# A change to a kernel

A Trainium2 kernel in raw Bass. Each change is traced through the code before it is run; then its result is given, and at the end why.

## The inputs

From the reference program:

~~~python
kernel_name = 'mk_hybrid_d1_jaxref_r8_d302f4'
~~~

The reference program's inputs, by name, type and shape:

~~~text
L0_attn_a_hidden_states: float32 [4, 256, 256]
L0_attn_a_in_proj_w: float32 [1344, 256]
L0_attn_a_conv_w: float32 [768, 4]
L0_attn_a_conv_b: float32 [768]
L0_attn_a_dt_bias: float32 [64]
L0_attn_a_A_log: float32 [64]
L0_attn_a_D: float32 [64]
L0_attn_a_norm_w: float32 [512]
L0_attn_a_out_proj_w: float32 [256, 512]
L0_attn_b_wq: float32 [256, 256]
L0_attn_b_wk: float32 [64, 256]
L0_attn_b_wv: float32 [64, 256]
L0_attn_b_wo: float32 [256, 256]
L0_ffn_router_w: float32 [8, 256]
L0_ffn_gate_up_proj: float32 [8, 256, 1024]
L0_ffn_down_proj: float32 [8, 512, 256]
L0_ffn_shared_gate_w: float32 [256, 512]
L0_ffn_shared_up_w: float32 [256, 512]
L0_ffn_shared_down_w: float32 [512, 256]
~~~

## The kernel

This version passes the check below. Parts that the changes do not touch are left out, as marked.

~~~python
from contextlib import ExitStack
import concourse.bass as bass
from concourse import mybir
from concourse.alu_op_type import AluOpType as ALU
F32 = mybir.dt.float32
BF16 = mybir.dt.bfloat16
I32 = mybir.dt.int32
U32 = mybir.dt.uint32
ACT = mybir.ActivationFunctionType
AX = mybir.AxisListType
P = 128
B, L, D = 4, 256, 256
TOK = B * L
NT = TOK // P
KD = D // P
EPS = 1e-5
E, FI = 8, 512
KF = FI // P
SHARED = E
NR = NT + E - 1
NJ = NT + NR
class Steps:
    def __init__(self):
        self.n = 0
    def step(self):
        self.n += 1
        return 1
def ffn_stage(nc, x, W, tag, load_behind=None, out=None):
    with ExitStack() as ctx:
        def sb(name, shape, dt=F32):
            return ctx.enter_context(nc.sbuf_tensor(tag + name, shape, dt))
        def ps(name, shape, dt=F32):
            return ctx.enter_context(nc.psum_tensor(tag + name, shape, dt))
        def sem(name):
            return ctx.enter_context(nc.semaphore(tag + name))
        C = W["consts"]
        meanvar = W["meanvar"]
        rstd = sb("rstd", [P, NT])
        vareps = sb("vareps", [P, NT])
        xn = sb("xn", [P, NT, D])
        xscaled = sb("xscaled", [P, NT, D])
        xnT = sb("xnT", [P, KD, TOK])
        logitT = sb("logitT", [E, TOK])
        logit = sb("logit", [P, NT, E])
        top = sb("top", [P, NT])
        score = sb("score", [P, NT])
        tmp = sb("tmp", [P, E * E])
        first = sb("first", [P, NT])
        onehot = sb("onehot", [P, NT, E])
        before = sb("before", [P, NT + 1, E])
        counts = sb("counts", [P, NT, E])
        tiles_of = sb("tiles_of", [P, E])
        tile_end = sb("tile_end", [P, E])
        base = sb("base", [P, E])
        rank = sb("rank", [P, NT, E])
        slotf = sb("slotf", [P, NT])
        slot = sb("slot", [P, NT], U32)
        expf = sb("expf", [1, NR])
        expert = sb("expert", [1, NR], I32)
        cmp = sb("cmp", [1, NR, E])
        xg = [sb(f"xg{i}", [P, D]) for i in range(2)]
# ... lines 62 to 67 left out
        gu = [ps(f"gu{i}", [P, 2 * FI]) for i in range(2)]
        pt = ps("pt", [P, KF * P])
        pd = [ps(f"pd{i}", [P, 512]) for i in range(2)]
        px = ps("px", [P, 512])
        dve_done = sem("dve_done")
        var_ready = sem("var_ready")
# ... lines 74 to 77 left out
        logitT_in_psum = sem("logitT_in_psum")
        logitT_ready = sem("logitT_ready")
        logit_in_psum = sem("logit_in_psum")
        top_ready = sem("top_ready")
        score_ready = sem("score_ready")
        onehot_ready = sem("onehot_ready")
        ranks_in_psum = sem("ranks_in_psum")
        route_ready = sem("route_ready")
        scattered = sem("scattered")
        gathered = [sem(f"gathered{t}") for t in range(NT)]
        xg_loaded = [sem(f"xg_loaded{i}") for i in range(2)]
        xgT_in_psum = sem("xgT_in_psum")
        xgT_ready = sem("xgT_ready")
# ... lines 91 to 97 left out
        x_ready = sem("x_ready")
# ... lines 99 to 101 left out
        slots_y = W["slots_y"]
        block = ctx.enter_context(nc.Block())
        LOOP = range(NT + 4, NJ - 1)
        ORDER = ([("shared", t) for t in range(5)] + [("routed", r) for r in range(12)] + [("shared", 5)]
                 + [("routed", r) for r in range(12, NR)] + [("shared", t) for t in range(6, NT)])
        STEP_OF = {tile: j for j, tile in enumerate(ORDER)}
        LOOP = range(10, 16)
        def routed(s):
            return ORDER[s][1] if 0 <= s < NJ and ORDER[s][0] == "routed" else None
        def steps(eng, step):
            for j in range(0, LOOP.start):
                step(j, j)
            with eng.Fori(0, len(LOOP) // 2) as i:
                for u in range(2):
                    step(2 * i + (LOOP.start + u), LOOP.start + u)
            for j in range(LOOP.stop, NJ + 2):
                step(j, j)
        @block.sync
        def _(sp):
            def load(r):
                sp.dma_start(xg[r % 2][:, :], slots_x[r * P:(r + 1) * P, :]).then_inc(xg_loaded[r % 2], 16)
            if load_behind:
                load_behind(sp)
            sp.wait_ge(scattered, 16 * NT)
            for r in range(2):
                load(r)
            for r in range(NR + 3):
                if r + 2 < NR:
                    sp.wait_ge(xgT_in_psum, r + 1)
                    load(r + 2)
                if r >= 3:
                    q = r - 3
                    sp.wait_ge(y_taken, STEP_OF["routed", q] + 1)
                    sp.dma_start(slots_y[q * P:(q + 1) * P, :], yout[q % 2][:, :]).then_inc(y_stored[q % 2], 16)
            if out is not None:
                for t in range(NT):
                    sp.wait_ge(x_ready, t + 1)
                    sp.dma_start(out[:, t, :], x[:, t, :]).then_inc(stored, 16)
                sp.wait_ge(stored, 16 * NT)
        @block.gpsimd
        def _(pool):
            pool.wait_ge(var_ready, 1)
            pool.tensor_tensor(rstd[:, :], vareps[:, :], C["minus_half"], ALU.pow).then_inc(rstd_ready, 1)
            for t in range(NT):
                pool.wait_ge(route_ready, 2 + t)
                pool.indirect_dma_start(out=slots_x, out_offset=bass.IndirectOffsetOnAxis(ap=slot[:, t:t + 1], axis=0),
                                        in_=xscaled[:, t, :], in_offset=None).then_inc(scattered, 16)
            pool.wait_ge(y_stored[0], 16 * ((NR + 1) // 2))
            pool.wait_ge(y_stored[1], 16 * (NR // 2))
            for t in range(NT):
                pool.indirect_dma_start(out=yback[:, t, :], out_offset=None, in_=slots_y,
                                        in_offset=bass.IndirectOffsetOnAxis(ap=slot[:, t:t + 1], axis=0)).then_inc(gathered[t], 16)
        @block.vector
        def _(dve):
            own = Steps()
            dve.tensor_scalar(vareps[:, :], meanvar[:, :, 1], EPS, None, ALU.add).then_inc(var_ready, 1)
            dve.wait_ge(rstd_ready, 1)
            for t in range(NT):
                dve.tensor_scalar(xn[:, t, :], x[:, t, :], meanvar[:, t, 0:1], rstd[:, t:t + 1],
                                  ALU.subtract, ALU.mult).then_inc(xn_ready, 1)
            dve.wait_ge(logitT_in_psum, 1)
            dve.tensor_copy(logitT[:, :], gu[1][0:E, :]).then_inc(logitT_ready, 1)
            dve.wait_ge(logit_in_psum, 1)
            dve.tensor_copy(logit[:, :, :], px[:, 0:NT * E].rearrange("p (t e) -> p t e", e=E)).then_inc(dve_done, own.step())
            dve.wait_ge(dve_done, own.n)
            dve.tensor_reduce(top[:, :], logit[:, :, :], AX.X, ALU.max).then_inc(top_ready, 1)
# ... lines 168 to 170 left out
            dve.wait_ge(dve_done, own.n)
            dve.tensor_tensor(t3, onehot[:, :, :], C["weigh"], ALU.mult).then_inc(dve_done, own.step())
            dve.wait_ge(dve_done, own.n)
            dve.tensor_reduce(first[:, :], t3, AX.X, ALU.max).then_inc(dve_done, own.step())
            dve.wait_ge(dve_done, own.n)
            dve.tensor_tensor(onehot[:, :, :], t3, first[:, :].unsqueeze(2).broadcast_to([P, NT, E]), ALU.is_equal).then_inc(onehot_ready, 1)
            dve.wait_ge(onehot_ready, 1)
            dve.wait_ge(ranks_in_psum, 1)
            pr = pd[0]
            dve.tensor_copy(rank[:, :, :], pr[:, 0:NT * E].rearrange("p (t e) -> p t e", e=E)).then_inc(dve_done, own.step())
            dve.tensor_copy(counts[:, :, :], pr[:, NT * E:2 * NT * E].rearrange("p (t e) -> p t e", e=E)).then_inc(dve_done, own.step())
            dve.memset(before[:, 0, :], 0.0).then_inc(dve_done, own.step())
            for t in range(NT):
                dve.wait_ge(dve_done, own.n)
                dve.tensor_tensor(before[:, t + 1, :], before[:, t, :], counts[:, t, :], ALU.add).then_inc(dve_done, own.step())
            dve.wait_ge(dve_done, own.n)
            dve.tensor_tensor(t3, before[:, NT, :].unsqueeze(2).broadcast_to([P, E, NT]), C["steps"], ALU.is_gt).then_inc(dve_done, own.step())
            dve.wait_ge(dve_done, own.n)
            dve.tensor_reduce(tiles_of[:, :], t3, AX.X, ALU.add).then_inc(dve_done, own.step())
            dve.wait_ge(dve_done, own.n)
            dve.tensor_tensor(t3, tiles_of[:, :].unsqueeze(1).broadcast_to([P, E, E]), C["upto"], ALU.mult).then_inc(dve_done, own.step())
            dve.wait_ge(dve_done, own.n)
            dve.tensor_reduce(tile_end[:, :], t3, AX.X, ALU.add).then_inc(dve_done, own.step())
            dve.wait_ge(dve_done, own.n)
            dve.tensor_tensor(base[:, :], tile_end[:, :], tiles_of[:, :], ALU.subtract).then_inc(dve_done, own.step())
            dve.tensor_tensor(rank[:, :, :], rank[:, :, :], before[:, 0:NT, :], ALU.add).then_inc(dve_done, own.step())
            dve.tensor_tensor(cmp[:, :, :], tile_end[0:1, :].unsqueeze(1).broadcast_to([1, NR, E]), C["tile_no"], ALU.is_le).then_inc(dve_done, own.step())
            dve.wait_ge(dve_done, own.n)
            dve.scalar_tensor_tensor(t3, base[:, :].unsqueeze(1).broadcast_to([P, NT, E]), float(P), rank[:, :, :], ALU.mult, ALU.add).then_inc(dve_done, own.step())
            dve.tensor_reduce(expf[:, :], cmp[:, :, :], AX.X, ALU.add).then_inc(dve_done, own.step())
            dve.wait_ge(dve_done, own.n)
            dve.tensor_tensor(rank[:, :, :], t3, onehot[:, :, :], ALU.mult).then_inc(dve_done, own.step())
            dve.tensor_copy(expert[:, :], expf[:, :]).then_inc(dve_done, own.step())
            dve.wait_ge(dve_done, own.n)
            dve.tensor_reduce(slotf[:, :], rank[:, :, :], AX.X, ALU.add).then_inc(dve_done, own.step())
            dve.wait_ge(dve_done, own.n)
            dve.tensor_copy(slot[:, :], slotf[:, :]).then_inc(route_ready, 1)
            dve.wait_ge(score_ready, 1)
            for t in range(NT):
                dve.tensor_scalar(xscaled[:, t, :], xn[:, t, :], score[:, t:t + 1], None, ALU.mult).then_inc(route_ready, 1)
            def step(j, s):
                u = s % 2
                r1 = routed(s + 1)
                if r1 is not None:
                    dve.wait_ge(xgT_in_psum, j + (r1 + 1 - s))
                    dve.wait_ge(gu_ready, j)
                    dve.tensor_copy(xgT[r1 % 2][:, :, :], px[:, 0:D].rearrange("p (k n) -> p k n", k=KD)).then_inc(xgT_ready, 1)
                if s < NJ:
                    dve.wait_ge(silu_ready, j + 1)
                    if s >= 2:
                        dve.wait_ge(hT_in_psum, j - 1)
                    dve.tensor_tensor(h[u][:, :], sg[u][:, :], gu[u][:, FI:], ALU.mult).then_inc(h_ready, 1)
                if s >= 2:
                    dve.wait_ge(y_in_psum, j - 1)
                    r = routed(s - 2)
                    if r is None:
                        t = ORDER[s - 2][1]
                        dve.tensor_tensor(x[:, t, :], x[:, t, :], pd[u][:, 0:D], ALU.add).then_inc(y_taken, 1)
                    else:
                        if r >= 2:
                            dve.wait_ge(y_stored[r % 2], 8 * (j + (r - s - r % 2)))
                        dve.tensor_copy(yout[r % 2][:, :], pd[u][:, 0:D]).then_inc(y_taken, 1)
            steps(dve, step)
            dve.wait_ge(y_taken, NJ)
            for t in range(NT):
                dve.wait_ge(gathered[t], 16)
                dve.tensor_tensor(x[:, t, :], x[:, t, :], yback[:, t, :], ALU.add).then_inc(x_ready, 1)
        @block.scalar
        def _(act):
            for g in range(NT // 2):
                act.wait_ge(xnT_in_psum, g + 1)
                act.activation(xnT[:, :, 2 * g * P:2 * (g + 1) * P], gu[0][:, (g % 2) * 512:(g % 2) * 512 + 512].rearrange("p (k n) -> p k n", k=KD),
                               ACT.Copy).then_inc(xnT_ready, 1)
            act.wait_ge(top_ready, 1)
            act.activation(score[:, :], top[:, :], ACT.Sigmoid).then_inc(score_ready, 1)
            def step(j, s):
                u = s % 2
                if s < NJ:
                    act.wait_ge(gu_ready, j + 1)
                    if s >= 2:
                        act.wait_ge(h_ready, j - 1)
                    act.activation(sg[u][:, :], gu[u][:, 0:FI], ACT.Silu).then_inc(silu_ready, 1)
                if 1 <= s <= NJ:
                    act.wait_ge(hT_in_psum, j)
                    if s >= 3:
                        act.wait_ge(y_in_psum, j - 2)
                    act.activation(hT[(u + 1) % 2][:, :, :], pt[:, :].rearrange("p (k n) -> p k n", k=KF), ACT.Copy).then_inc(hT_ready, 1)
            steps(act, step)
        @block.tensor
        def _(pe):
# ... lines 261 to 276 left out
            def logits_to_tokens():
                pe.wait_ge(logitT_ready, 1)
                for t in range(NT):
                    mm = pe.transpose(px[:, t * E:(t + 1) * E], logitT[:, t * P:(t + 1) * P], ident[0:E, 0:E])
                mm.then_inc(logit_in_psum, 1)
            def ranks():
                pe.wait_ge(onehot_ready, 1)
                oh = onehot[:, :, :].rearrange("p t e -> p (t e)")
                pe.matmul(pd[0][:, 0:NT * E], C["below"], oh, start=True, stop=True)
                pe.matmul(pd[0][:, NT * E:2 * NT * E], C["ones"], oh, start=True, stop=True).then_inc(ranks_in_psum, 1)
            def gate_up(u, lhsT, e):
                for half in range(2):
                    cols = slice(half * FI, (half + 1) * FI)
                    for k in range(KD):
                        rhs = W["gate_up"][:, bass.ds(e, 1), k, cols].rearrange("p a n -> p (a n)")
                        mm = pe.matmul(gu[u][:, cols], lhsT(k), rhs, start=(k == 0), stop=(k == KD - 1))
                mm.then_inc(gu_ready, 1)
            def down(u, e):
                for k in range(KF):
                    rhs = W["down"][:, bass.ds(e, 1), k, :].rearrange("p a n -> p (a n)")
                    mm = pe.matmul(pd[u][:, 0:D], hT[u][:, k, :], rhs, start=(k == 0), stop=(k == KF - 1))
                mm.then_inc(y_in_psum, 1)
            def with_expert(r, may_be_unused, work, bank, done):
                e = pe.value_load(expert[0:1, bass.ds(r, 1)], min_val=0, max_val=E)
                if not may_be_unused:
                    work(e)
                    return
                with pe.If(e < E):
                    work(e)
                with pe.If(e > E - 1):
                    pe.matmul(bank[:, 0:E], ident, ident[:, 0:E], start=True, stop=True).then_inc(done, 1)
            def step(j, s):
                u = s % 2
                if s < NJ:
                    r = routed(s)
                    if s >= 2:
                        pe.wait_ge(h_ready, j - 1)
                    if r is None:
                        t = ORDER[s][1]
                        gate_up(u, lambda k: xnT[:, k, t * P:(t + 1) * P], SHARED)
                    else:
                        pe.wait_ge(xgT_ready, j + (r + 1 - s))
                        if r == 0:
                            pe.wait_ge(W["late_loads"][1], 32)
                        may_be_unused = r >= NT or s in LOOP and routed(LOOP.stop - 1) >= NT
                        with_expert(j + (r - s), may_be_unused, lambda e: gate_up(u, lambda k: xgT[r % 2][:, k, :], e), gu[u], gu_ready)
                if s == 0:
                    logits_to_tokens()
                if s == 1:
                    ranks()
                if s >= 2:
                    r = routed(s - 2)
                    pe.wait_ge(hT_ready, j - 1)
                    if s == 2:
                        pe.wait_ge(W["late_loads"][0], 16)
                    if s >= 4:
                        pe.wait_ge(y_taken, j - 3)
                    if r is None:
                        down(u, SHARED)
                    else:
                        may_be_unused = r >= NT or s in LOOP and routed(LOOP.stop - 3) >= NT
                        with_expert(j + (r - s), may_be_unused, lambda e: down(u, e), pd[u], y_in_psum)
                if 1 <= s <= NJ:
                    pe.wait_ge(h_ready, j)
                    for k in range(KF):
                        mm = pe.transpose(pt[:, k * P:(k + 1) * P], h[(u + 1) % 2][:, k * P:(k + 1) * P], ident)
                    mm.then_inc(hT_in_psum, 1)
                r1 = routed(s + 1)
                if r1 is not None:
                    pe.wait_ge(xg_loaded[r1 % 2], 8 * (j + (r1 + 2 - s - r1 % 2)))
                    if r1 >= 1:
                        pe.wait_ge(xgT_ready, j + (r1 - s))
                    for k in range(KD):
                        mm = pe.transpose(px[:, k * P:(k + 1) * P], xg[r1 % 2][:, k * P:(k + 1) * P], ident)
                    mm.then_inc(xgT_in_psum, 1)
            steps(pe, step)
H, HKV, HD = 32, 8, 8
G, HALF, REP = HKV // 2, 2, H // HKV
TS = L // P
ROWS = 64
TYPES = 6
QKV = (H + 2 * HKV) * HD
QK = (H + HKV) * HD
def attention_stage(nc, x, W, tag):
    with ExitStack() as ctx:
        def sb(name, shape, dt=F32):
            return ctx.enter_context(nc.sbuf_tensor(tag + name, shape, dt))
        def ps(name, shape, dt=F32):
            return ctx.enter_context(nc.psum_tensor(tag + name, shape, dt))
        def sem(name):
            return ctx.enter_context(nc.semaphore(tag + name))
        C = W["consts"]
        SB, FB, LAG = 3, 3, 2
        stats = sb("stats", [P, TS, 6])
        meanvar = sb("meanvar", [P, TS, 2])
        rstd = sb("rstd", [P, TS])
        vareps = sb("vareps", [P, TS])
        xn = sb("xn", [P, TS, D])
# ... lines 375 to 383 left out
        V = [sb(f"V{i}", [P, TS, HKV, 32]) for i in range(3)]
        top = sb("top", [P, TS, H])
# ... lines 386 to 397 left out
        dve_done = sem("dve_done")
        blank = sem("blank")
        var_ready = sem("var_ready")
# ... lines 401 to 420 left out
        x_ready = sem("x_ready")
        BLOCKS = [(tt, kv, sbk) for tt in range(TS) for kv in range(HKV) for sbk in range(tt + 1)]
        NU = len(BLOCKS)
        ENDS = {b * NU + last + LAG: (HKV // 4) * TS * b + q for b in range(B)
                for q, last in enumerate(n for n, (tt, kv, sbk) in enumerate(BLOCKS) if kv % 4 == 3 and sbk == tt)}
        SLOTS = range(-1, B * NU + LAG + 4)
        SEQ = []
        def pieces(kind, b, t, who, slots_of_parts):
            SEQ.extend((kind, b, t, m, who, g) for m, g in enumerate(slots_of_parts))
        for nb in range(B):
            def at(*slots, first=None, second=None, third=None):
                if nb == 0:
                    return first or [-1] * len(slots)
                own = {1: second, 2: third}.get(nb) or slots
                return [(nb - 1) * NU + g for g in own]
            def rate(first, count, each):
                return [first + m // each for m in range(count)]
            pieces("xnT", nb, 0, "act", at(-2, second=[6]))
# ... lines 439 to 451 left out
        GO = {g: [n for n, f in enumerate(SEQ) if f[5] == g] for g in SLOTS}
        NORM_AT = {-1: [1], **{(b - 1) * NU - 3: [b] for b in range(2, B)}}
        LATE_STATS = {(B - 1) * NU + 13 + t: t for t in range(NT - TS)}
        LATE_STATS.update({max(e for e, q in ENDS.items() if q == 2 * t + 1) + 3: t for t in range(NT - TS, NT)})
        def take_no(n):
            who = SEQ[n][4]
            return taken[who], sum(f[4] == who for f in SEQ[:n + 1])
        def place(*piece):
            return next(n for n, f in enumerate(SEQ) if f[:4] == piece)
        block = ctx.enter_context(nc.Block())
        @block.gpsimd
        def _(pool):
            for b in range(B):
                pool.wait_ge(var_ready, b + 1)
                pool.tensor_tensor(rstd[:, :], vareps[:, :], C["minus_half"][:, 0:TS], ALU.pow).then_inc(rstd_ready, 1)
                if b == 0:
                    for i in range(3):
                        if i < 2:
                            pool.memset(kz[i][:, :, :, :], 0.0).then_inc(blank, 1)
                        pool.memset(V[i][:, :, :, HD + 1:], 0.0).then_inc(blank, 1)
        @block.vector
        def _(dve):
            own = Steps()
            def normalise(b):
                for q in range(TS):
                    dve.bn_stats(stats[:, q, :], x[:, TS * b + q, :]).then_inc(dve_done, own.step())
                dve.wait_ge(dve_done, own.n)
                for q in range(TS):
                    dve.bn_aggr(meanvar[:, q, :], stats[:, q, :]).then_inc(dve_done, own.step())
                dve.wait_ge(dve_done, own.n)
                dve.tensor_scalar(vareps[:, :], meanvar[:, :, 1], EPS, None, ALU.add).then_inc(var_ready, 1)
                dve.wait_ge(rstd_ready, b + 1)
                if b >= 1:
                    dve.wait_ge(front_in_psum, place("xnT", b - 1, 1, 0) + 1)
                for q in range(TS):
                    dve.tensor_scalar(xn[:, q, :], x[:, TS * b + q, :], meanvar[:, q, 0:1], rstd[:, q:q + 1],
                                      ALU.subtract, ALU.mult).then_inc(xn_ready, 1)
            normalise(0)
            dve.tensor_copy(identb[:, :], C["ident"]).then_inc(tables_ready, 1)
            dve.tensor_copy(hide[:, :, :], C["hide"].unsqueeze(1).broadcast_to([P, HALF, P])).then_inc(tables_ready, 1)
            dve.memset(qs[:, :, :, TYPES * HD:], 0.0).then_inc(tables_ready, 1)
# ... lines 493 to 497 left out
            def front(n):
# ... lines 499 to 504 left out
                if kind == "qkv":
# ... lines 506 to 508 left out
                    rb = ropeB[:, :].rearrange("p (h j) -> p h j", j=2)
                    dve.tensor_tensor(ropeA[:, :], src[:, 0:QK], cosT, ALU.mult).then_inc(dve_done, own.step())
                    dve.tensor_tensor(rb[:, :, 0], qk[:, :, 1], sn[:, :, 0], ALU.mult).then_inc(dve_done, own.step())
                    dve.tensor_tensor(rb[:, :, 1], qk[:, :, 0], sn[:, :, 1], ALU.mult).then_inc(dve_done, own.step())
                    if b >= 3:
                        dve.wait_ge(pv_done, (b - 2) * NU)
                    dve.wait_ge(dve_done, own.n)
                    dve.tensor_copy(V[b % 3][:, t, :, 0:HD], src[:, QK:QKV].rearrange("p (h d) -> p h d", d=HD)).then_inc(tk, 1)
                    dve.tensor_tensor(ropeA[:, :], ropeA[:, :], ropeB[:, :], ALU.add).then_inc(dve_done, own.step())
                    dve.wait_ge(dve_done, own.n)
                    if TS * b + t >= 1:
# ... lines 520 to 540 left out
                if (kind == "max0" and m == G * REP // 2 - 1) or (kind == "max1" and m == G * REP - 1):
                    at = TYPES * HD
                    dve.wait_ge(tk, no)
                    dve.tensor_scalar(qs[:, t, :, at], top[:, t, :], -1.0, None, ALU.mult).then_inc(dve_done, own.step())
                    dve.wait_ge(dve_done, own.n)
                    dve.scalar_tensor_tensor(rest[:, :], top[:, t, :], -1.0, qs[:, t, :, at], ALU.mult, ALU.subtract).then_inc(dve_done, own.step())
# ... lines 547 to 585 left out
        def _(act):
            def copy_q1(n):
                kind, b, t = SEQ[n][:3]
                if kind == "qkv":
                    act.wait_ge(parts_ready, TS * b + t + 1)
                    if b >= 1:
                        act.wait_ge(front_in_psum, place("qTb", b - 1, t, 1) + 1)
                    q1 = parts[:, 0, 0:H * HD].rearrange("p (h d) -> p h d", d=HD).unsqueeze(2).broadcast_to([P, H, 3, HD])
                    act.activation(qs[:, t, :, 0:3 * HD].rearrange("p h (r d) -> p h r d", d=HD), q1, ACT.Copy).then_inc(q1_copied, 1)
            def front(n):
                kind, b, t, m, who, _ = SEQ[n]
                if who != "act":
                    return
                src = pf[n % FB]
                act.wait_ge(front_in_psum, n + 1)
                tk = take_no(n)[0]
                if kind in ("kT", "qTb") and b >= 2:
                    act.wait_ge(scores_ready, (b - 1) * NU)
                if kind == "xnT":
                    act.activation(xnT[:, :, t * P:(t + 1) * P], src[:, 0:KD * P].rearrange("p (k n) -> p k n", k=KD), ACT.Copy).then_inc(tk, 1)
                if kind == "kT":
                    act.wait_ge(blank, 1 + 2 * (b % 2))
                    kT = src[:, 0:G * P // 2].bitcast(BF16).rearrange("p (g n) -> p g n", g=G)
                    act.activation(kz[b % 2][0:ROWS, :, 0, t * P:(t + 1) * P], kT[0:ROWS], ACT.Copy).then_inc(kz_half, 1)
                    act.activation(kz[b % 2][ROWS:P, :, 1, t * P:(t + 1) * P], kT[ROWS:P], ACT.Copy).then_inc(tk, 1)
                if kind in ("qTa", "qTb"):
                    dst = qTa if kind == "qTa" else qTb[b % 2][:, :, :, :].rearrange("p g i n -> p (g i) n")
                    act.activation(dst[:, 8 * m:8 * m + 8, t * P:(t + 1) * P], src[:, :].bitcast(BF16).rearrange("p (g n) -> p g n", g=8), ACT.Copy).then_inc(tk, 1)
            for g in SLOTS:
                if 0 <= g < B * NU:
                    act.wait_ge(scores_ready, g + 1)
                    if g >= SB:
                        act.wait_ge(pv_done, g - SB + 1)
                    act.activation(probs[g % SB][:, :], sT[g % SB][:, :], ACT.Exp).then_inc(probs_ready, 1)
                if g >= 1:
                    for n in GO[g - 1]:
                        copy_q1(n)
                for n in GO[g]:
                    if g == -1:
                        copy_q1(n)
                    front(n)
                if g in ENDS:
                    q = ENDS[g]
                    act.wait_ge(pv_done, g - LAG + 1)
                    if q >= 1:
                        act.wait_ge(o_in_psum, q)
                    act.activation(oT[:, :, :], po[:, :].rearrange("p (i t) -> p i t", i=REP), ACT.Copy).then_inc(oT_ready, 1)
# ... lines 633 to 692 left out
            def weigh(g):
                b = g // NU
                tt, kv, sbk = BLOCKS[g % NU]
                pe.wait_ge(probs_ready, g + 1)
                if (kv % 4, sbk) == (0, 0) and g >= 1:
                    pe.wait_ge(oT_ready, ENDS[max(e for e in ENDS if e < g + LAG)] + 1)
                pe.matmul(po[32 * (kv % 4):32 * (kv % 4) + 32, :], V[b % 3][:, sbk, kv, :], probs[g % SB][:, :],
                          start=(sbk == 0), stop=(sbk == tt)).then_inc(pv_done, 1)
# ... lines 701 to 734 left out
D_IN, HEADS, PD, NS, TAPS = 512, 64, 8, 128, 4
Q = 32
CB_ = D_IN // P
NB = CB_ + 2
NCH = L // Q
CPT = P // Q
HG = HEADS // CPT
PAD = TAPS - 1
def ssd_stage(nc, x, W, tag, load):
    with ExitStack() as ctx:
        def sb(name, shape, dt=F32):
            return ctx.enter_context(nc.sbuf_tensor(tag + name, shape, dt))
        def ps(name, shape, dt=F32):
            return ctx.enter_context(nc.psum_tensor(tag + name, shape, dt))
        def sem(name):
            return ctx.enter_context(nc.semaphore(tag + name))
        C = W["consts"]
        stats = sb("stats", [P, NT, 6])
        meanvar = sb("meanvar", [P, NT, 2])
        rstd = sb("rstd", [P, NT])
        vareps = sb("vareps", [P, NT])
# ... lines 756 to 759 left out
        CT = [sb(f"CT{i}", [P, L]) for i in range(2)]
# ... lines 761 to 775 left out
        S = [sb(f"S{i}", [P, D_IN]) for i in range(2)]
# ... lines 777 to 787 left out
        xn = gates[:, :, :, :].rearrange("p i t (u n) -> p (i t u) n", n=D)
# ... lines 789 to 795 left out
        dve_done = sem("dve_done")
        act_done = sem("act_done")
        prepared = sem("prepared")
        var_ready = sem("var_ready")
# ... lines 800 to 828 left out
        x_ready = sem("x_ready")
        wo_ready = sem("wo_ready")
        SEQ = ([("xnT", 0, q, "act", -1) for q in range(NT // 2)] + [("dtT", 0, 0, "act", -1)]
# ... lines 832 to 840 left out
        GO = {g: [n for n, f in enumerate(SEQ) if f[4] == g] for g in range(-1, B * NCH + 4)}
        def take_no(n):
            who = SEQ[n][3]
            return taken[who], sum(f[3] == who for f in SEQ[:n + 1])
        def place(kind, b, t=0):
            return next(n for n, f in enumerate(SEQ) if f[:3] == (kind, b, t))
        NG = B * NCH
        SLOTS = range(-1, NG + 4)
        def tile_at(g, after):
            T = (g - after) // CPT - 1
            return T if (g - after) % CPT == 0 and 0 <= T < NT else None
        block = ctx.enter_context(nc.Block())
        @block.sync
        def _(sp):
            load(sp)
        @block.gpsimd
        def _(pool):
            pool.memset(raw[:, :, 0:PAD], 0.0).then_inc(prepared, 1)
            pool.memset(zerob[:, :], 0.0).then_inc(prepared, 1)
            pool.wait_ge(W["loaded"]["common"], 16)
            pool.wait_ge(var_ready, 1)
            pool.tensor_tensor(rstd[:, :], vareps[:, :], C["minus_half"], ALU.pow).then_inc(rstd_ready, 1)
            for i in range(3):
                pool.memset(xbd[i], 0.0).then_inc(prepared, 1)
                pool.memset(Bz[i][:, :, :], 0.0).then_inc(prepared, 1)
            pool.wait_ge(W["loaded"]["for_ssd"], 16)
            pool.wait_ge(dAq_ready, 1)
            for g in SLOTS:
                if 0 <= g < NG:
                    if g >= 2:
                        pool.wait_ge(seg_ready, g - 1)
                    pool.tensor_tensor(spread[g % 2][:, :, :], dAq[:, g, :].unsqueeze(2).broadcast_to([P, HG, Q]),
                                       C["tri"].unsqueeze(1).broadcast_to([P, HG, Q]), ALU.mult).then_inc(spread_ready, 1)
                g1 = g - 1
                if 0 <= g1 < NG and 1 <= g1 % NCH < NCH - 1:
                    b, c = g1 // NCH, g1 % NCH
                    pool.wait_ge(state_ready, b * (NCH - 1) + c)
                    dec = chdec[:, c % CPT, g1 // CPT, :].unsqueeze(2).broadcast_to([P, HEADS, PD])
                    pool.tensor_tensor(Sd[:, :].rearrange("p (h d) -> p h d", d=PD), S[c % 2][:, :].rearrange("p (h d) -> p h d", d=PD),
                                       dec, ALU.mult).then_inc(decayed, 1)
                T = tile_at(g, 2)
                if T is not None:
                    pool.wait_ge(msq_ready, T + 1)
                    pool.tensor_tensor(rms[:, :], msq[:, :], C["minus_half"][:, 0:1], ALU.pow).then_inc(rms_ready, 1)
        @block.vector
        def _(dve):
# ... lines 887 to 906 left out
            def front(n):
# ... lines 908 to 948 left out
                if kind == "xtok":
                    T = TS * b + t
# ... lines 951 to 970 left out
            for g in SLOTS:
# ... lines 972 to 997 left out
                T = tile_at(g, 0)
# ... lines 999 to 1012 left out
                T = tile_at(g, 2)
# ... lines 1014 to 1016 left out
                T = tile_at(g, 3)
# ... lines 1018 to 1028 left out
        def _(act):
# ... lines 1030 to 1032 left out
            def front(n):
# ... lines 1034 to 1070 left out
                if kind == "btok":
                    T = TS * b + t
# ... lines 1073 to 1079 left out
            for g in SLOTS:
# ... lines 1081 to 1085 left out
                T = tile_at(g, 1)
# ... lines 1087 to 1091 left out
                T = tile_at(g, 2)
# ... lines 1093 to 1098 left out
        def _(pe):
# ... lines 1100 to 1147 left out
            for g in SLOTS:
# ... lines 1149 to 1182 left out
                T = tile_at(g, 1)
# ... lines 1184 to 1190 left out
                T = tile_at(g, 2)
# ... lines 1192 to 1197 left out
COMMON = [("ident", P), ("ones", P), ("below", P), ("minus_half", NT), ("weigh", NT * E), ("steps", E * NT),
          ("upto", E * E), ("tile_no", NR * E)]
FOR_SSD = [("tri", Q), ("behind", P), ("upto_t", P), ("rows_of", CPT * P), ("A_log", HEADS), ("D", HEADS), ("dt_bias", 1),
           ("conv_w", NB * TAPS), ("conv_b", NB), ("norm_w", CB_)]
FOR_ATT = [("hide", P), ("cos", TS * QK), ("sin", TS * QK)]
LATE = 3
def views(buffer, fields):
    got, at = {}, 0
    for name, width in fields:
        got[name] = buffer[:, at:at + width]
        at += width
    return got
def width_of(fields):
    return sum(width for _, width in fields)
def hybrid_layer(nc, hidden, ssd_in, ssd_out, qkv, wo, gate_up, down, router, common, for_ssd, for_att, out):
    slots_x = nc.dram_tensor("slots_x", [NR * P, D], F32).ap()
    slots_y = nc.dram_tensor("slots_y", [NR * P, D], F32).ap()
    with ExitStack() as ctx:
        def sb(stack, name, shape):
            return stack.enter_context(nc.sbuf_tensor(name, shape, F32))
        def sem(name):
            return ctx.enter_context(nc.semaphore(name))
# ... lines 1220 to 1228 left out
        late_loads = [sem("shared_down_load"), sem("routed_loads")]
        att_loads = sem("att_loads")
        C = views(common_sb, COMMON)
        for name, inner in (("weigh", E), ("steps", NT), ("upto", E)):
            C[name] = C[name].rearrange("p (a b) -> p a b", b=inner)
        C["tile_no"] = C["tile_no"][0:1, :].rearrange("p (a b) -> p a b", b=E)
# ... lines 1235 to 1237 left out
        W = dict(**norm, consts=C, slots_x=slots_x, slots_y=slots_y, gate_up=gate_up_sb, router=router_sb)
# ... lines 1239 to 1261 left out
                def _(sp):
                    sp.wait_ge(slots_cleared, 16)
                    sp.wait_ge(expert_loads, 32)
# ... lines 1265 to 1272 left out
        def load_behind(sp):
            sp.dma_start(down_sb[:, E, :, :], down[:, E, :, :]).then_inc(late_loads[0], 16)
            sp.dma_start(gate_up_sb[:, 0:LATE, :, :], gate_up[:, 0:LATE, :, :]).then_inc(late_loads[1], 16)
            sp.dma_start(down_sb[:, 0:E, :, :], down[:, 0:E, :, :]).then_inc(late_loads[1], 16)
            sp.dma_start(qkv_sb[:, :, :], qkv).then_inc(att_loads, 16)
            sp.dma_start(wo_sb[:, :, :], wo).then_inc(att_loads, 16)
            sp.dma_start(for_att_sb[:, :], for_att).then_inc(att_loads, 16)
# ... lines 1280 to 1283 left out
            def _(sp):
                sp.wait_ge(att_loads, 48)
        attention_stage(nc, x, dict(**norm, consts={**C, **att}, qkv=qkv_sb, wo=wo_sb), "att_")
        ffn_stage(nc, x, W, "ffn2_", out=out)
def kernel(**inputs):
# ... lines 1289 to 1291 left out
    def given(name):
        return np.asarray(inputs["L0_" + name])
    def chunks(w, rows):
        return w.reshape(rows, P, -1).transpose(1, 0, 2)
    k = np.arange(P)
    same = k[:, None] // Q == k[None, :] // Q
    tables = {
        "ident": np.eye(P), "ones": np.ones((P, P)), "below": k[:, None] < k[None, :],
        "minus_half": np.full((P, NT), -0.5),
        "weigh": np.tile(float(E) - np.arange(E), (P, NT)),
        "steps": np.tile(float(P) * np.arange(NT), (P, E)),
        "upto": np.tile((np.arange(E)[None, :] <= np.arange(E)[:, None]).reshape(-1), (P, 1)),
        "tile_no": np.tile(np.repeat(np.arange(float(NR)), E), (P, 1)),
        "tri": k[:, None] % Q <= np.arange(Q)[None, :],
        "behind": same & (k[:, None] > k[None, :]), "upto_t": same & (k[:, None] <= k[None, :]),
        "rows_of": np.concatenate([np.tile((k[:, None] // Q == q), (1, P)) for q in range(CPT)], 1),
# ... lines 1308 to 1315 left out
    tables.update({
        "A_log": np.tile(given("attn_a_A_log"), (P, 1)), "D": np.tile(given("attn_a_D"), (P, 1)),
        "dt_bias": np.tile(given("attn_a_dt_bias"), P // HEADS)[:, None],
# ... lines 1319 to 1321 left out
    def packed(fields):
        return np.concatenate([np.asarray(tables[name], np.float32) for name, _ in fields], 1)
# ... lines 1324 to 1338 left out
    for name, a in arrays.items():
        feed[name] = np.ascontiguousarray(a)
        args.append(nc.dram_tensor(name, feed[name].shape, mybir.dt.from_np(feed[name].dtype), kind="ExternalInput").ap())
    args.append(nc.dram_tensor("out", (P, NT, D), F32, kind="ExternalOutput").ap())
# ... lines 1343 to 1346 left out
~~~

## The check

Each version is built for the chip and then run in the instruction-level simulator with its race detector on. The run must end, and the outputs must be finite and agree with the reference within bounds. A version can fail by a data race, a semaphore race, a deadlock, NaN or inf, wrong values, a read of memory that it has not written, or a refusal by the build. The simulator fills memory that was never written with NaN and refuses most reads of bytes that still belong to an earlier tile.

## Change 1, to the kernel above

~~~diff
--- before.py
+++ after.py
@@ -102,14 +102,14 @@
         slots_y = W["slots_y"]
         block = ctx.enter_context(nc.Block())
         LOOP = range(NT + 4, NJ - 1)
-        ORDER = ([("shared", t) for t in range(5)] + [("routed", r) for r in range(12)] + [("shared", 5)]
-                 + [("routed", r) for r in range(12, NR)] + [("shared", t) for t in range(6, NT)])
+        ORDER = ([("shared", t) for t in range(5)] + [("routed", r) for r in range(NR)]
+                 + [("shared", t) for t in range(5, NT)])
         STEP_OF = {tile: j for j, tile in enumerate(ORDER)}
-        LOOP = range(10, 16)
+        LOOP = range(10, 18)
         def routed(s):
             return ORDER[s][1] if 0 <= s < NJ and ORDER[s][0] == "routed" else None
-        def steps(eng, step):
-            for j in range(0, LOOP.start):
+        def steps(eng, step, first=0):
+            for j in range(first, LOOP.start):
                 step(j, j)
             with eng.Fori(0, len(LOOP) // 2) as i:
                 for u in range(2):
@@ -159,55 +159,6 @@
             for t in range(NT):
                 dve.tensor_scalar(xn[:, t, :], x[:, t, :], meanvar[:, t, 0:1], rstd[:, t:t + 1],
                                   ALU.subtract, ALU.mult).then_inc(xn_ready, 1)
-            dve.wait_ge(logitT_in_psum, 1)
-            dve.tensor_copy(logitT[:, :], gu[1][0:E, :]).then_inc(logitT_ready, 1)
-            dve.wait_ge(logit_in_psum, 1)
-            dve.tensor_copy(logit[:, :, :], px[:, 0:NT * E].rearrange("p (t e) -> p t e", e=E)).then_inc(dve_done, own.step())
-            dve.wait_ge(dve_done, own.n)
-            dve.tensor_reduce(top[:, :], logit[:, :, :], AX.X, ALU.max).then_inc(top_ready, 1)
-            dve.wait_ge(top_ready, 1)
-            t3 = tmp[:, :].rearrange("p (t e) -> p t e", e=E)
-            dve.tensor_tensor(onehot[:, :, :], logit[:, :, :], top[:, :].unsqueeze(2).broadcast_to([P, NT, E]), ALU.is_ge).then_inc(dve_done, own.step())
-            dve.wait_ge(dve_done, own.n)
-            dve.tensor_tensor(t3, onehot[:, :, :], C["weigh"], ALU.mult).then_inc(dve_done, own.step())
-            dve.wait_ge(dve_done, own.n)
-            dve.tensor_reduce(first[:, :], t3, AX.X, ALU.max).then_inc(dve_done, own.step())
-            dve.wait_ge(dve_done, own.n)
-            dve.tensor_tensor(onehot[:, :, :], t3, first[:, :].unsqueeze(2).broadcast_to([P, NT, E]), ALU.is_equal).then_inc(onehot_ready, 1)
-            dve.wait_ge(onehot_ready, 1)
-            dve.wait_ge(ranks_in_psum, 1)
-            pr = pd[0]
-            dve.tensor_copy(rank[:, :, :], pr[:, 0:NT * E].rearrange("p (t e) -> p t e", e=E)).then_inc(dve_done, own.step())
-            dve.tensor_copy(counts[:, :, :], pr[:, NT * E:2 * NT * E].rearrange("p (t e) -> p t e", e=E)).then_inc(dve_done, own.step())
-            dve.memset(before[:, 0, :], 0.0).then_inc(dve_done, own.step())
-            for t in range(NT):
-                dve.wait_ge(dve_done, own.n)
-                dve.tensor_tensor(before[:, t + 1, :], before[:, t, :], counts[:, t, :], ALU.add).then_inc(dve_done, own.step())
-            dve.wait_ge(dve_done, own.n)
-            dve.tensor_tensor(t3, before[:, NT, :].unsqueeze(2).broadcast_to([P, E, NT]), C["steps"], ALU.is_gt).then_inc(dve_done, own.step())
-            dve.wait_ge(dve_done, own.n)
-            dve.tensor_reduce(tiles_of[:, :], t3, AX.X, ALU.add).then_inc(dve_done, own.step())
-            dve.wait_ge(dve_done, own.n)
-            dve.tensor_tensor(t3, tiles_of[:, :].unsqueeze(1).broadcast_to([P, E, E]), C["upto"], ALU.mult).then_inc(dve_done, own.step())
-            dve.wait_ge(dve_done, own.n)
-            dve.tensor_reduce(tile_end[:, :], t3, AX.X, ALU.add).then_inc(dve_done, own.step())
-            dve.wait_ge(dve_done, own.n)
-            dve.tensor_tensor(base[:, :], tile_end[:, :], tiles_of[:, :], ALU.subtract).then_inc(dve_done, own.step())
-            dve.tensor_tensor(rank[:, :, :], rank[:, :, :], before[:, 0:NT, :], ALU.add).then_inc(dve_done, own.step())
-            dve.tensor_tensor(cmp[:, :, :], tile_end[0:1, :].unsqueeze(1).broadcast_to([1, NR, E]), C["tile_no"], ALU.is_le).then_inc(dve_done, own.step())
-            dve.wait_ge(dve_done, own.n)
-            dve.scalar_tensor_tensor(t3, base[:, :].unsqueeze(1).broadcast_to([P, NT, E]), float(P), rank[:, :, :], ALU.mult, ALU.add).then_inc(dve_done, own.step())
-            dve.tensor_reduce(expf[:, :], cmp[:, :, :], AX.X, ALU.add).then_inc(dve_done, own.step())
-            dve.wait_ge(dve_done, own.n)
-            dve.tensor_tensor(rank[:, :, :], t3, onehot[:, :, :], ALU.mult).then_inc(dve_done, own.step())
-            dve.tensor_copy(expert[:, :], expf[:, :]).then_inc(dve_done, own.step())
-            dve.wait_ge(dve_done, own.n)
-            dve.tensor_reduce(slotf[:, :], rank[:, :, :], AX.X, ALU.add).then_inc(dve_done, own.step())
-            dve.wait_ge(dve_done, own.n)
-            dve.tensor_copy(slot[:, :], slotf[:, :]).then_inc(route_ready, 1)
-            dve.wait_ge(score_ready, 1)
-            for t in range(NT):
-                dve.tensor_scalar(xscaled[:, t, :], xn[:, t, :], score[:, t:t + 1], None, ALU.mult).then_inc(route_ready, 1)
             def step(j, s):
                 u = s % 2
                 r1 = routed(s + 1)
@@ -230,11 +181,67 @@
                         if r >= 2:
                             dve.wait_ge(y_stored[r % 2], 8 * (j + (r - s - r % 2)))
                         dve.tensor_copy(yout[r % 2][:, :], pd[u][:, 0:D]).then_inc(y_taken, 1)
-            steps(dve, step)
+            dve.wait_ge(logitT_in_psum, 1)
+            dve.tensor_copy(logitT[:, :], gu[1][0:E, :]).then_inc(logitT_ready, 1)
+            dve.wait_ge(logit_in_psum, 1)
+            dve.tensor_copy(logit[:, :, :], px[:, 0:NT * E].rearrange("p (t e) -> p t e", e=E)).then_inc(dve_done, own.step())
+            dve.wait_ge(dve_done, own.n)
+            dve.tensor_reduce(top[:, :], logit[:, :, :], AX.X, ALU.max).then_inc(top_ready, 1)
+            dve.wait_ge(top_ready, 1)
+            t3 = tmp[:, :].rearrange("p (t e) -> p t e", e=E)
+            dve.tensor_tensor(onehot[:, :, :], logit[:, :, :], top[:, :].unsqueeze(2).broadcast_to([P, NT, E]), ALU.is_ge).then_inc(dve_done, own.step())
+            dve.wait_ge(dve_done, own.n)
+            dve.tensor_tensor(t3, onehot[:, :, :], C["weigh"], ALU.mult).then_inc(dve_done, own.step())
+            dve.wait_ge(dve_done, own.n)
+            dve.tensor_reduce(first[:, :], t3, AX.X, ALU.max).then_inc(dve_done, own.step())
+            dve.wait_ge(dve_done, own.n)
+            dve.tensor_tensor(onehot[:, :, :], t3, first[:, :].unsqueeze(2).broadcast_to([P, NT, E]), ALU.is_equal).then_inc(onehot_ready, 1)
+            step(0, 0)
+            dve.wait_ge(onehot_ready, 1)
+            dve.wait_ge(ranks_in_psum, 1)
+            pr = pd[0]
+            dve.tensor_copy(rank[:, :, :], pr[:, 0:NT * E].rearrange("p (t e) -> p t e", e=E)).then_inc(dve_done, own.step())
+            dve.tensor_copy(counts[:, :, :], pr[:, NT * E:2 * NT * E].rearrange("p (t e) -> p t e", e=E)).then_inc(dve_done, own.step())
+            dve.memset(before[:, 0, :], 0.0).then_inc(dve_done, own.step())
+            for t in range(NT):
+                dve.wait_ge(dve_done, own.n)
+                dve.tensor_tensor(before[:, t + 1, :], before[:, t, :], counts[:, t, :], ALU.add).then_inc(dve_done, own.step())
+            dve.wait_ge(dve_done, own.n)
+            step(1, 1)
+            dve.tensor_tensor(t3, before[:, NT, :].unsqueeze(2).broadcast_to([P, E, NT]), C["steps"], ALU.is_gt).then_inc(dve_done, own.step())
+            dve.wait_ge(dve_done, own.n)
+            dve.tensor_reduce(tiles_of[:, :], t3, AX.X, ALU.add).then_inc(dve_done, own.step())
+            dve.wait_ge(dve_done, own.n)
+            dve.tensor_tensor(t3, tiles_of[:, :].unsqueeze(1).broadcast_to([P, E, E]), C["upto"], ALU.mult).then_inc(dve_done, own.step())
+            dve.wait_ge(dve_done, own.n)
+            dve.tensor_reduce(tile_end[:, :], t3, AX.X, ALU.add).then_inc(dve_done, own.step())
+            dve.wait_ge(dve_done, own.n)
+            dve.tensor_tensor(base[:, :], tile_end[:, :], tiles_of[:, :], ALU.subtract).then_inc(dve_done, own.step())
+            dve.tensor_tensor(rank[:, :, :], rank[:, :, :], before[:, 0:NT, :], ALU.add).then_inc(dve_done, own.step())
+            dve.tensor_tensor(cmp[:, :, :], tile_end[0:1, :].unsqueeze(1).broadcast_to([1, NR, E]), C["tile_no"], ALU.is_le).then_inc(dve_done, own.step())
+            dve.wait_ge(dve_done, own.n)
+            dve.scalar_tensor_tensor(t3, base[:, :].unsqueeze(1).broadcast_to([P, NT, E]), float(P), rank[:, :, :], ALU.mult, ALU.add).then_inc(dve_done, own.step())
+            dve.tensor_reduce(expf[:, :], cmp[:, :, :], AX.X, ALU.add).then_inc(dve_done, own.step())
+            dve.wait_ge(dve_done, own.n)
+            dve.tensor_tensor(rank[:, :, :], t3, onehot[:, :, :], ALU.mult).then_inc(dve_done, own.step())
+            dve.tensor_copy(expert[:, :], expf[:, :]).then_inc(dve_done, own.step())
+            dve.wait_ge(dve_done, own.n)
+            dve.tensor_reduce(slotf[:, :], rank[:, :, :], AX.X, ALU.add).then_inc(dve_done, own.step())
+            dve.wait_ge(dve_done, own.n)
+            dve.tensor_copy(slot[:, :], slotf[:, :]).then_inc(route_ready, 1)
+            dve.wait_ge(score_ready, 1)
+            for t in range(NT):
+                dve.tensor_scalar(xscaled[:, t, :], xn[:, t, :], score[:, t:t + 1], None, ALU.mult).then_inc(route_ready, 1)
+            steps(dve, step, 2)
             dve.wait_ge(y_taken, NJ)
             for t in range(NT):
                 dve.wait_ge(gathered[t], 16)
                 dve.tensor_tensor(x[:, t, :], x[:, t, :], yback[:, t, :], ALU.add).then_inc(x_ready, 1)
+                if out is None:
+                    dve.wait_ge(x_ready, t + 1)
+                    dve.bn_stats(W["stats"][:, t, :], x[:, t, :]).then_inc(dve_done, own.step())
+                    dve.wait_ge(dve_done, own.n)
+                    dve.bn_aggr(meanvar[:, t, :], W["stats"][:, t, :]).then_inc(dve_done, own.step())
         @block.scalar
         def _(act):
             for g in range(NT // 2):
@@ -320,6 +327,14 @@
                             pe.wait_ge(W["late_loads"][1], 32)
                         may_be_unused = r >= NT or s in LOOP and routed(LOOP.stop - 1) >= NT
                         with_expert(j + (r - s), may_be_unused, lambda e: gate_up(u, lambda k: xgT[r % 2][:, k, :], e), gu[u], gu_ready)
+                r1 = routed(s + 1)
+                if r1 is not None:
+                    pe.wait_ge(xg_loaded[r1 % 2], 8 * (j + (r1 + 2 - s - r1 % 2)))
+                    if r1 >= 1:
+                        pe.wait_ge(xgT_ready, j + (r1 - s))
+                    for k in range(KD):
+                        mm = pe.transpose(px[:, k * P:(k + 1) * P], xg[r1 % 2][:, k * P:(k + 1) * P], ident)
+                    mm.then_inc(xgT_in_psum, 1)
                 if s == 0:
                     logits_to_tokens()
                 if s == 1:
@@ -341,14 +356,6 @@
                     for k in range(KF):
                         mm = pe.transpose(pt[:, k * P:(k + 1) * P], h[(u + 1) % 2][:, k * P:(k + 1) * P], ident)
                     mm.then_inc(hT_in_psum, 1)
-                r1 = routed(s + 1)
-                if r1 is not None:
-                    pe.wait_ge(xg_loaded[r1 % 2], 8 * (j + (r1 + 2 - s - r1 % 2)))
-                    if r1 >= 1:
-                        pe.wait_ge(xgT_ready, j + (r1 - s))
-                    for k in range(KD):
-                        mm = pe.transpose(px[:, k * P:(k + 1) * P], xg[r1 % 2][:, k * P:(k + 1) * P], ident)
-                    mm.then_inc(xgT_in_psum, 1)
             steps(pe, step)
 H, HKV, HD = 32, 8, 8
 G, HALF, REP = HKV // 2, 2, H // HKV
@@ -367,8 +374,7 @@
             return ctx.enter_context(nc.semaphore(tag + name))
         C = W["consts"]
         SB, FB, LAG = 3, 3, 2
-        stats = sb("stats", [P, TS, 6])
-        meanvar = sb("meanvar", [P, TS, 2])
+        meanvar = W["meanvar"]
         rstd = sb("rstd", [P, TS])
         vareps = sb("vareps", [P, TS])
         xn = sb("xn", [P, TS, D])
@@ -473,18 +479,12 @@
         def _(dve):
             own = Steps()
             def normalise(b):
-                for q in range(TS):
-                    dve.bn_stats(stats[:, q, :], x[:, TS * b + q, :]).then_inc(dve_done, own.step())
-                dve.wait_ge(dve_done, own.n)
-                for q in range(TS):
-                    dve.bn_aggr(meanvar[:, q, :], stats[:, q, :]).then_inc(dve_done, own.step())
-                dve.wait_ge(dve_done, own.n)
-                dve.tensor_scalar(vareps[:, :], meanvar[:, :, 1], EPS, None, ALU.add).then_inc(var_ready, 1)
+                dve.tensor_scalar(vareps[:, :], meanvar[:, TS * b:TS * (b + 1), 1], EPS, None, ALU.add).then_inc(var_ready, 1)
                 dve.wait_ge(rstd_ready, b + 1)
                 if b >= 1:
                     dve.wait_ge(front_in_psum, place("xnT", b - 1, 1, 0) + 1)
                 for q in range(TS):
-                    dve.tensor_scalar(xn[:, q, :], x[:, TS * b + q, :], meanvar[:, q, 0:1], rstd[:, q:q + 1],
+                    dve.tensor_scalar(xn[:, q, :], x[:, TS * b + q, :], meanvar[:, TS * b + q, 0:1], rstd[:, q:q + 1],
                                       ALU.subtract, ALU.mult).then_inc(xn_ready, 1)
             normalise(0)
             dve.tensor_copy(identb[:, :], C["ident"]).then_inc(tables_ready, 1)
~~~

### Trace

1. The hunks, in diff order.
   - `ORDER` and `LOOP`: routed tiles now run unbroken after shared 0-4, and `LOOP` becomes `range(10, 18)`. `steps` gains `first`.
   - DVE routing code moves below `def step`, with `step(0, 0)` after the `onehot_ready` increment and `step(1, 1)` after the `before` loop. `steps(dve, step, 2)` follows. Touched: `gu`, `px`, `pd[0]`, `h_ready`, `silu_ready`.
   - DVE tail: when `out is None`, `bn_stats`/`bn_aggr` write `W["stats"]` and `meanvar`.
   - PE: the `px` transposes of `xg` move ahead of `logits_to_tokens`, `ranks`, `down` and the `h` transposes.
   - Attention: local `stats` and `meanvar` go; `meanvar = W["meanvar"]`, read at `TS * b + q`.

2. Schedule numbers. NT=8, NR=8+8-1=15, NJ=23. `ORDER` has shared 0-4 at steps 0-4, routed 0-14 at steps 5-19 and shared 5-7 at steps 20-22, which is 23 entries. The loop covers 10..17 in four trips of two. In it `routed(s)` is s-5 (5..12), `routed(s-2)` is s-7 (3..10) and `routed(s+1)` is s-4 (6..13). Every one is routed, the offsets are constant and the parities are fixed by u. `may_be_unused` uses routed(17)=12 and routed(15)=10, both at least 8, so the loop body is guarded throughout. This hunk holds.

3. Loop semaphore arithmetic. `8 * (j + (r1 + 2 - s - r1 % 2))` with s=10, r1=6 gives 8*(j-2): at j=10 that is 64, four loads of parity 0 (r=0,2,4,6), as needed. At j=16, r1=12, it is 112, seven loads. For `y_stored`, s=10, r=3: 8*(10-7-1)=16, one earlier store of parity 1 (r=1), right. For `xgT_ready`, s=10, r=5 gives j-4=6, right. Step 18 (static) has r=13 and r1=14; step 19 has no r1. The counts agree.

4. PE transposes moved. Does `px` get overwritten early? First use is step 4 (r1=0), after `xg_loaded[0] >= 8*(4-2)=16`. SP loads only after `scattered >= 128`, which needs `route_ready`, which DVE increments after `dve.tensor_copy(logit...)` has read `px`. At step 5, r1=1 waits `xgT_ready >= 1`, the copy of r1=0. Steps 0 and 1 have `routed(s+1)` None, so logits are not disturbed. Closed by those waits.

5. Does that move deadlock? PE step 4 waits for the load before `down`. The load needs DVE routing, which contains `step(0,0)` (needs `silu_ready` 1) and `step(1,1)` (needs `silu_ready` 2). ACT issues score first (`top_ready`, before both), then Silu after `gu_ready` 1 and 2, which PE gives in steps 0 and 1. PE step 1 also waits `onehot_ready`, incremented before `step(0,0)`. PE's end-of-step-1 wait `h_ready >= 1` is met by `step(0,0)`. No cycle here. Later, SP iteration r waits `xgT_in_psum` r+1 (PE step r+4) and then for the `y_taken` of tile r-3 (DVE step r+4); the next load, r+3, is needed only by PE step r+7. That flows.

6. Early gate_up and `gu[1]`. PE step 1 overwrites `gu[1]`, which held `logitT`. `logits_to_tokens` in PE step 0 waits `logitT_ready`, incremented by the DVE read. Closed.

7. `pd[0]`: who uses it around routing? `ranks()` in PE step 1 writes `pd[0][:, 0:NT * E]` and the next 64 columns. DVE reads both with `pr = pd[0]`, `dve.tensor_copy(rank...)` and `dve.tensor_copy(counts...)`. The next writer is `down(u, SHARED)` in PE step 2, u=0: `pe.matmul(pd[u][:, 0:D], ...)`, columns 0..255, covering columns 0..127 that DVE reads. What makes PE step 2 follow those copies?

8. List every PE wait between `ranks` and that `down`.
   - End of step 1: `pe.wait_ge(h_ready, j)` with j=1.
   - Step 2 start: `pe.wait_ge(h_ready, j - 1)`, value 1.
   - Step 2: `r1 = routed(3)` is None, so the moved block adds no wait.
   - `pe.wait_ge(hT_ready, j - 1)`, value 1.
   - `late_loads[0]` 16, from SP.
   - `y_taken` applies only for s >= 4.
   
   The wait for `h_ready` 2 comes only after `down`, at the end of step 2.

9. Which DVE instruction gives `h_ready` 1? It is the `tensor_tensor(h[0]...)` of `step(0, 0)`. Before the change all steps ran after the whole routing block, so `h_ready` 1 implied the two copies of `pd[0]` had been issued earlier on DVE's queue. Now `step(0, 0)` stands before `dve.wait_ge(ranks_in_psum, 1)`, so `h_ready` 1 says nothing of `rank` and `counts`. Only `step(1, 1)`, `h_ready` 2, follows them.

10. Can `hT_ready` 1 carry the order? ACT step 1 waits `gu_ready` 2 and `hT_in_psum` 1; for s < 2 there is no `h_ready` wait and for s < 3 no `y_in_psum` wait. `hT_in_psum` 1 comes from PE step 1 after `h_ready` 1. Nothing on that path passes DVE's rank copies. `late_loads[0]` is a DMA started by the printed `load_behind`, which has no wait on DVE; `ffn2_` issues none at that point, and SP's `scattered` wait follows it in either case. So the path is empty.

11. Consequence: the DVE reads of `pd[0]` and PE's step-2 `down` write to the same bytes and bank are unordered. In time the copies are short and likely finish first, since PE has transposes, a gate/up and ACT's copy in between, so values may well come out right. That is only timing. The Trainium skill's PSUM page says TensorE and VectorE must be kept apart by semaphore per bank and quadrant, and that the hardware does not arbitrate.

12. Other banks: step 3's `down` writes `pd[1]`, not read by routing, and waits `h_ready` 2. `gu[0]` rewritten at step 2 waits `h_ready` 1, after `step(0,0)`'s read. Those close.

13. DVE neighbours: `step(1, 1)` touches `h[1]`, `sg[1]`, `gu[1]`, not `t3` or `before`, and the `dve_done` wait precedes it. `t3` is defined before use.

14. Tail statistics: `bn_stats` waits `x_ready` t+1 for its input, and `bn_aggr` waits `dve_done` for the stats. The last `bn_aggr` is read by attention in a later Block. Whether `norm` holds "stats", and whether `LATE_STATS` uses these same buffers, lies in left-out lines, so nothing is concluded there. In attention, `meanvar[:, TS * b:TS * (b + 1), 1]` is [P, 2], matching `vareps`; normalise(3) runs at slot 2*NU-3, ahead of the first `LATE_STATS` slot 3*NU+13.

15. Weighing: the loop, the moved transposes and the deadlock question close. The `pd[0]` pair has no ordering chain on any schedule, so the race detector is expected to report it in the first FFN stage, between the rank/counts copies and step 2's `down`. The forecast is a data race.

Verdict before the run: it fails with a data race (chance of passing: 8 in 100).

### Result

The version failed with a data race.

~~~text
PsumBankConflict: PSUM bank conflict (core 0): PE WRITE(ffn1_pd0) and the earlier DVE READ(ffn1_pd0) both use PSUM bank 5, partitions 0-31, and nothing orders them: the earlier instruction is DVE instruction #481 and engine PE is only synchronized with DVE instructions through #479.
Prior Instruction I-2603 : DVE TensorCopy out=[dt.float32@ffn1_counts_set:[[64, 128], [1, 64]]] in=[dt.float32@ffn1_pd0_set+64:[[512, 128], [1, 64]]]  update:S[ffn1_dve_done]++1
Current Instruction I-3040 :  PE Matmult wait:S[shared_down_load]>=16 out=[dt.float32@ffn1_pd0_set:[[512, 128], [1, 256]]] in=[dt.float32@down_sb_set+8192:[[9216, 128], [1, 256]], dt.float32@ffn1_hT0_set:[[512, 128], [1, 128]]] start_tensor_calc=True stop_tensor_calc=False tile_size=(128, 128) tile_position=(0, 0) 
~~~

## Trying a fix

Steps 7 to 9 of the trace found this. DVE #481 is the `counts` copy from `ffn1_pd0`; PE is synchronized only through #479, before that copy. The PE write waiting on `shared_down_load` is step 2's `down`. It needs `h_ready` 2, whose increment follows both copies.

~~~diff
--- before.py
+++ after.py
@@ -344,4 +344,5 @@
                     pe.wait_ge(hT_ready, j - 1)
                     if s == 2:
+                        pe.wait_ge(h_ready, 2)
                         pe.wait_ge(W["late_loads"][0], 16)
                     if s >= 4:
~~~

`step(1, 1)` gives `h_ready` 2 after a `dve_done` wait that covers both `pd[0]` copies. It needs `silu_ready` 2, hence `gu_ready` 2 from PE step 1, so no cycle forms; PE already waits for 2 later in step 2. Increment 3 follows 1 and 2 on DVE, so no semaphore race arises. The remaining risk is a fault hidden in the tail statistics or the unprinted use of `LATE_STATS`. Chance of passing: 87 in 100.

The patched version passed the check.

The pass confirms that ordering step 2's `down` after `h_ready` 2 closes the conflict without a deadlock; the patched version was not run on a chip. It cures the fault but orders more than needed: `down` also waits for the `before` loop and `step(1, 1)`, an overlap given up. A semaphore of its own on the `counts` copy would order only what is needed. The rest of the change stays, and no hunk of it was tested alone.

## Why change 1 failed

The deciding rule is from the Trainium skill's PSUM page: accesses by TensorE and VectorE to one bank and quadrant have to be kept apart by a semaphore, as the hardware does not arbitrate. Before the change all DVE steps followed the routing block, so `h_ready` at 1 covered the copies too. On a chip an overlap raises `PSUM_COLLISION` or corrupts the read. Whether these two overlap in time was not run.

The trace in hindsight. Steps 7 to 10 decided it, and they hold: they name the bank, list PE's waits and show that no path from the copies reaches `down`. One number in step 14 is false: the first `LATE_STATS` slot is 3*NU+12, not 3*NU+13, because the `update` line puts tile 6 at the end for q = 13, slot 3*NU+7+LAG, plus 3. `normalise(3)` at slot 2*NU-3 still comes ahead of it, so nothing rests on that number. The patched version keeps the moved `px` transposes, the new `LOOP` and the tail statistics. Its pass shows that in the simulator nothing closed in steps 2 to 6, and nothing in the left-out lines that step 14 set aside, makes the check fail. Step 11's remark that values may well come out right remains not run.

To carry over. When an instruction that increments a semaphore is moved ahead of reads or writes on its own queue, check every wait on that count in other engines that had relied on it to cover those accesses, here the next `pd[0]` writer.
